# A change to a kernel

A Trainium2 kernel in raw Bass. Each change is traced through the code before it is run; then its result is given, and at the end why.

## The reference

~~~python
import numpy as np
import jax
import jax.numpy as jnp
def _softmax(x, axis=-1):
    return jax.nn.softmax(x, axis=axis)
def _gelu(x):
    return jax.nn.gelu(x, approximate=True)
def _silu(x):
    return jax.nn.silu(x)
def _sigmoid(x):
    return jax.nn.sigmoid(x)
def _layernorm(x, axis=-1, eps=1e-05):
    m = jnp.mean(x, axis=axis, keepdims=True)
    v = jnp.var(x, axis=axis, keepdims=True)
    return (x - m) / jnp.sqrt(v + eps)
def _scatter_add(tgt, idx, src, axis=0):
    return tgt.at[idx].add(src)
def _segment_sum(src, seg, n):
    return jax.ops.segment_sum(src, seg, n)
kernel_name = 'mk_adj_resnorm_d1_adj_r2_59a106'
def setup_inputs(seed: int=0):
    np.random.seed(seed)
    _w = jnp.asarray
    def _rec_inputs():
        import jax
        import jax.numpy as jnp
        _gk = jax.random.key(seed)
        x = -0.000929 + 1 * jax.random.normal(jax.random.fold_in(_gk, 1), (8192, 64), jnp.float32)
        _a = jax.random.bernoulli(jax.random.fold_in(_gk, 2), 0.000488281, (8192, 8192))
        _a = jnp.logical_or(_a, jnp.swapaxes(_a, -1, -2))
        _a = jnp.logical_or(_a, jnp.eye(8192, dtype=bool))
        _af = _a.astype(jnp.float32)
        _af = _af * jax.random.uniform(jax.random.fold_in(_gk, 3), (8192, 8192), jnp.float32, 0.05, 6.10351e-05)
        adj = _af
        return (x, adj)
    x, adj = _rec_inputs()
    def _L0_gnn_setup():
        import jax, jax.numpy as jnp
        import numpy as np
        N, D = (8192, 64)
        key = jax.random.key(seed)
        k1, k2, k3, k4 = jax.random.split(key, 4)
        X = jax.random.normal(k1, (N, D), dtype=jnp.float32)
        A_hat = jax.random.uniform(k2, (N, N), dtype=jnp.float32) / N
        w = jax.random.uniform(k3, (N,), dtype=jnp.float32)
        W_agg = jax.random.normal(k4, (D, D), dtype=jnp.float32) * (1.0 / np.sqrt(D))
        return {'X': X, 'A_hat': A_hat, 'w': w, 'W_agg': W_agg}
    _L0_gnn_all = _L0_gnn_setup()
    _L0_gnn_in = {k: v for k, v in _L0_gnn_all.items() if k in ('w', 'W_agg')}
    del _L0_gnn_all
    return {'x': x, 'adj': adj, 'L0_gnn_w': _L0_gnn_in['w'], 'L0_gnn_W_agg': _L0_gnn_in['W_agg']}
def reference(x, adj, L0_gnn_w, L0_gnn_W_agg):
    import jax
    import jax.numpy as jnp
    def _L0_gnn_ref(X, A_hat, w, W_agg):
        import jax, jax.numpy as jnp
        import numpy as np
        N, D = (8192, 64)
        agg = A_hat @ (X @ W_agg)
        aggregated_term = w[:, None] * jax.nn.relu(agg)
        residual_term = (1.0 - w)[:, None] * X
        return aggregated_term + residual_term
    x = _layernorm(x + _L0_gnn_ref(x, adj, L0_gnn_w, L0_gnn_W_agg), axis=-1)
    return x
_drawn_inputs = setup_inputs
def setup_inputs(seed=0):
    import zlib
    import numpy as np
    out = dict(_drawn_inputs(seed))
    spreads = {}
    factors = {}
    for name, (base, spread) in spreads.items():
        noise = np.random.default_rng([zlib.crc32(name.encode()), seed]).standard_normal(out[name].shape)
        drawn = base * np.exp(spread * noise) if base else spread * noise
        out[name] = jnp.asarray(drawn.astype(out[name].dtype))
    for name, factor in factors.items():
        out[name] = (out[name] * factor).astype(out[name].dtype)
    return out
~~~

## The kernel

This version passes the check below.

~~~python
import concourse.bass as bass
from concourse import mybir
from contextlib import ExitStack
P = 128
D = 64
EPS = 1e-5
HALVES = 1
MAIN_SLOTS = 4
MID_SLOTS = 3
LAST_SLOTS = 1
SUB = 64
MAIN_LOADS = (22, 22, 20)
MID_LOADS = (16, 12, 12, 8, 8, 4, 2, 2)
LAST_LOADS = (10, 12, 12, 10, 7, 5, 4, 2, 2)
def gnn_residual_layernorm(nc, x, adj_main, adj_mid, adj_last, w, w_agg, out):
    fp32 = mybir.dt.float32
    ALU = mybir.AluOpType
    ACT = mybir.ActivationFunctionType
    AX = mybir.AxisListType
    T = x.shape[0] // P
    G = adj_main.shape[0]
    MID, LAST = G, G + 1
    MID_T0 = G * MAIN_SLOTS
    LAST_T0 = MID_T0 + MID_SLOTS
    COLS, MID_COLS = MAIN_SLOTS * P, MID_SLOTS * P
    C = len(MAIN_LOADS)
    SLOT = max(MAIN_LOADS) * COLS
    LAST_AT = T * MID_COLS
    assert SUB == T == sum(MAIN_LOADS) == sum(MID_LOADS) == sum(LAST_LOADS) and LAST_T0 + LAST_SLOTS == T
    assert LAST_AT + T * P <= C * SLOT and LAST_AT > (C - 1) * SLOT
    DVE_PRE = 2
    DVE_GROUP, VAR_STEP = 7, 6
    LAST_STEP0 = DVE_PRE + LAST * DVE_GROUP
    LAST_VAR_STEP = 4
    ctx = ExitStack()
    with ctx:
        def sb(name, shape):
            return ctx.enter_context(nc.sbuf_tensor(name, shape, fp32))
        def psum(name, shape):
            return ctx.enter_context(nc.psum_tensor(name, shape, fp32))
        def sem(name):
            return ctx.enter_context(nc.semaphore(name))
        ring = sb("ring", [P, C * SLOT])
        x_sb = sb("x_sb", [P, T, D])
        res = sb("res", [P, T, D])
        w_sb = sb("w_sb", [P, T])
        two_minus_w = sb("two_minus_w", [P, T])
        wagg2 = sb("wagg2", [P, D])
        eps = sb("eps", [P, 1])
        aggT = sb("aggT", [P, COLS])
        y = sb("y", [P, MAIN_SLOTS, D])
        sq = sb("sq", [P, MAIN_SLOTS, D])
        rowsum = sb("rowsum", [P, MAIN_SLOTS])
        varsum = sb("varsum", [P, MAIN_SLOTS])
        std = sb("std", [P, MAIN_SLOTS])
        rstd = sb("rstd", [P, MAIN_SLOTS])
        y_last = sb("y_last", [P, D])
        rstd_last = sb("rstd_last", [P, 1])
        std_last = sb("std_last", [P, 1])
        stats = sb("stats", [P, 6])
        mv = sb("mv", [P, 2])
        bank = psum("bank", [P, 8, 512])
        acc = bank[:, 0]
        mid_acc = bank[:, 1, 0:MID_COLS]
        last_acc = bank[:, 2, 0:P]
        rows_ps = bank[:, 3, 0:MAIN_SLOTS * D]
        mid_rows = bank[:, 4, 0:MID_SLOTS * D]
        last_rows = bank[:, 5, 0:D]
        loaded = [sem(f"loaded{c}") for c in range(C)]
        mid_loaded = [sem(f"mid_loaded{k}") for k in range(len(MID_LOADS))]
        last_loaded = [sem(f"last_loaded{k}") for k in range(len(LAST_LOADS))]
        slot_free = sem("slot_free")
        x_in, w_in, wagg_in = sem("x_in"), sem("w_in"), sem("wagg_in")
        eps_ready = sem("eps_ready")
        mid_done, last_done = sem("mid_done"), sem("last_done")
        agg_copied = sem("agg_copied")
        rows_done = sem("rows_done")
        dve_step = sem("dve_step")
        std_ready = sem("std_ready")
        out_ready = sem("out_ready")
        stored = sem("stored")
        out_rows = out.rearrange("(p t) d -> p t d", p=P)
        block = ctx.enter_context(nc.Block())
        @block.sync
        def _(sp):
            sp.dma_start(x_sb[:], x.rearrange("(p t) d -> p t d", p=P)).then_inc(x_in, 16)
            sp.dma_start(w_sb[:], w.rearrange("(p t) -> p t", p=P)).then_inc(w_in, 16)
            def main_load(c, load):
                j, n = sum(MAIN_LOADS[:c]), MAIN_LOADS[c]
                sp.dma_start(ring[:, c * SLOT:c * SLOT + n * COLS], load[:, :, j:j + n].rearrange("o q s n -> (o q) (s n)")
                             ).then_inc(loaded[c], 16)
            for c in range(C):
                main_load(c, adj_main[0:1, 0])
            with sp.Fori(1, G) as g:
                for c in range(C):
                    sp.wait_ge(slot_free, g * C + (c + 1 - C))
                    main_load(c, adj_main[bass.ds(g, 1), 0])
            j, freed = 0, 0
            for k, n in enumerate(MID_LOADS):
                while freed * SLOT < (j + n) * MID_COLS:
                    freed += 1
                    sp.wait_ge(slot_free, (G - 1) * C + freed)
                sp.dma_start(ring[:, j * MID_COLS:(j + n) * MID_COLS],
                             adj_mid[0, :, j:j + n].rearrange("q s n -> q (s n)")).then_inc(mid_loaded[k], 16)
                j += n
            sp.wait_ge(slot_free, G * C)
            j = 0
            for k, n in enumerate(LAST_LOADS):
                sp.dma_start(ring[:, LAST_AT + j * P:LAST_AT + (j + n) * P],
                             adj_last[:, j:j + n].rearrange("q s n -> q (s n)")).then_inc(last_loaded[k], 16)
                j += n
            sp.wait_ge(out_ready, LAST)
            sp.dma_start(out_rows[:, 0:LAST_T0], res[:, 0:LAST_T0]).then_inc(stored, 16)
        @block.gpsimd
        def _(pool):
            nc.gpsimd.memset(eps[:], EPS).then_inc(eps_ready, 1)
        @block.tensor
        def _(pe):
            pe.wait_ge(x_in, 16)
            pe.wait_ge(wagg_in, 32)
            def contract(into, at, cols, j0, n):
                for s in range(n):
                    j = j0 + s
                    last = nc.tensor.matmul(into[j % 2 * D:(j % 2 + 1) * D, 0:cols], x_sb[:, j],
                                            ring[:, at + s * cols:at + (s + 1) * cols], start=j < 2, stop=j >= T - 2)
                return last
            def turn_back(rows, n, copied):
                pe.wait_ge(agg_copied, copied)
                for i in range(n):
                    last = nc.tensor.matmul(rows[:, i * D:(i + 1) * D], aggT[:, i * P:(i + 1) * P], wagg2[:], start=True, stop=True)
                last.then_inc(rows_done, 1)
            with pe.Fori(0, G) as g:
                for c in range(C):
                    pe.wait_ge(loaded[c], g * 16 + 16)
                    contract(acc, c * SLOT, COLS, sum(MAIN_LOADS[:c]), MAIN_LOADS[c]).then_inc(slot_free, 1)
                pe.wait_ge(dve_step, g * DVE_GROUP + DVE_PRE)
                turn_back(rows_ps, MAIN_SLOTS, g + 1)
            j = 0
            for k, n in enumerate(MID_LOADS):
                pe.wait_ge(mid_loaded[k], 16)
                last = contract(mid_acc, j * MID_COLS, MID_COLS, j, n)
                j += n
            last.then_inc(mid_done, 1)
            turn_back(mid_rows, MID_SLOTS, MID + 1)
            j = 0
            for k, n in enumerate(LAST_LOADS):
                pe.wait_ge(last_loaded[k], 16)
                last = contract(last_acc, LAST_AT + j * P, P, j, n)
                j += n
            last.then_inc(last_done, 1)
            turn_back(last_rows, LAST_SLOTS, LAST + 1)
        @block.scalar
        def _(act):
            for h in range(2):
                act.dma_start(wagg2[h * D:(h + 1) * D, :], w_agg).then_inc(wagg_in, 16)
            nc.scalar.preload_act_table_set("sqrt_and_others")
            act.wait_ge(eps_ready, 1)
            def std_of(out_std, var, scale, var_step):
                act.wait_ge(dve_step, var_step)
                nc.scalar.activation(out_std, var, ACT.Sqrt, bias=eps[:, 0:1], scale=scale).then_inc(std_ready, 1)
            with act.Fori(0, G) as g:
                act.wait_ge(slot_free, g * C + C)
                nc.scalar.copy(aggT[:], acc).then_inc(agg_copied, 1)
                std_of(std[:], varsum[:], 1.0 / D, g * DVE_GROUP + (DVE_PRE + VAR_STEP))
                act.wait_ge(out_ready, g + 1)
            act.wait_ge(mid_done, 1)
            nc.scalar.copy(aggT[:, 0:MID_COLS], mid_acc).then_inc(agg_copied, 1)
            std_of(std[:, 0:MID_SLOTS], varsum[:, 0:MID_SLOTS], 1.0 / D, MID * DVE_GROUP + (DVE_PRE + VAR_STEP))
            act.wait_ge(last_done, 1)
            nc.scalar.copy(aggT[:, 0:P], last_acc).then_inc(agg_copied, 1)
            std_of(std_last[:], mv[:, 1:2], 1.0, LAST_STEP0 + LAST_VAR_STEP)
            act.wait_ge(out_ready, LAST + 1)
            act.dma_start(out_rows[:, LAST_T0:T], res[:, LAST_T0:T]).then_inc(stored, 16)
            act.wait_ge(stored, 2 * 16)
        @block.vector
        def _(dve):
            def step(instruction, count):
                instruction.then_inc(dve_step, 1)
                dve.wait_ge(dve_step, count)
            def over_row(v):
                return v.rearrange("p (n o) -> p n o", o=1).to_broadcast([P, v.shape[1], D])
            dve.wait_ge(w_in, 16)
            step(nc.vector.tensor_scalar(two_minus_w[:], w_sb[:], -1.0, 2.0, ALU.mult, ALU.add), 1)
            dve.wait_ge(x_in, 16)
            step(nc.vector.tensor_tensor(res[:], x_sb[:], over_row(two_minus_w[:]), ALU.mult), DVE_PRE)
            def normalise(g, t0, n, base):
                v, s, residual = y[:, 0:n], sq[:, 0:n], res[:, bass.ds(t0, n)]
                step(nc.vector.tensor_tensor(v, v, residual, ALU.add), base + 2)
                step(nc.vector.tensor_reduce(rowsum[:, 0:n], v, AX.X, ALU.add), base + 3)
                step(nc.vector.scalar_tensor_tensor(out=v, in0=over_row(rowsum[:, 0:n]), scalar=-1.0 / D, in1=v,
                                                    op0=ALU.mult, op1=ALU.add), base + 4)
                step(nc.vector.tensor_tensor(s, v, v, ALU.mult), base + 5)
                step(nc.vector.tensor_reduce(varsum[:, 0:n], s, AX.X, ALU.add), base + VAR_STEP)
                dve.wait_ge(std_ready, g + 1)
                step(nc.vector.reciprocal(rstd[:, 0:n], std[:, 0:n]), base + DVE_GROUP)
                nc.vector.tensor_tensor(residual, v, over_row(rstd[:, 0:n]), ALU.mult).then_inc(out_ready, 1)
            def weigh(rows, t0, n, base):
                step(nc.vector.scalar_tensor_tensor(out=y[:, 0:n], in0=rows.rearrange("p (n d) -> p n d", d=D), scalar=0.0,
                                                    in1=over_row(w_sb[:, bass.ds(t0, n)]), op0=ALU.max, op1=ALU.mult), base + 1)
            with dve.Fori(0, G) as g:
                base = g * DVE_GROUP + DVE_PRE
                dve.wait_ge(rows_done, g + 1)
                weigh(rows_ps, g * MAIN_SLOTS, MAIN_SLOTS, base)
                normalise(g, g * MAIN_SLOTS, MAIN_SLOTS, base)
            base = MID * DVE_GROUP + DVE_PRE
            dve.wait_ge(rows_done, MID + 1)
            weigh(mid_rows, MID_T0, MID_SLOTS, base)
            normalise(MID, MID_T0, MID_SLOTS, base)
            v, t = y_last[:], LAST_T0
            dve.wait_ge(rows_done, LAST + 1)
            step(nc.vector.tensor_scalar(v, last_rows, 0.0, w_sb[:, t:t + 1], ALU.max, ALU.mult), LAST_STEP0 + 1)
            step(nc.vector.tensor_tensor(v, v, res[:, t], ALU.add), LAST_STEP0 + 2)
            step(nc.vector.bn_stats(stats[:], v), LAST_STEP0 + 3)
            step(nc.vector.bn_aggr(mv[:], stats[:]), LAST_STEP0 + LAST_VAR_STEP)
            dve.wait_ge(std_ready, LAST + 1)
            step(nc.vector.reciprocal(rstd_last[:], std_last[:]), LAST_STEP0 + 5)
            nc.vector.tensor_scalar(res[:, t], v, mv[:, 0:1], rstd_last[:, 0:1], ALU.subtract, ALU.mult).then_inc(out_ready, 1)
def kernel(x, adj, L0_gnn_w, L0_gnn_W_agg):
    import numpy as np
    import concourse.bacc as bacc
    from concourse.bass_utils import run_bass_kernel_spmd
    n = x.shape[0]
    t = n // P
    c = t // SUB
    g = (t - MID_SLOTS - LAST_SLOTS) // MAIN_SLOTS
    mid_t0 = g * MAIN_SLOTS
    last_t0 = mid_t0 + MID_SLOTS
    a = np.asarray(adj).reshape(P, t, P, t)
    main = a[:, :mid_t0].reshape(P, g, MAIN_SLOTS // HALVES, HALVES, P, c, SUB).transpose(1, 5, 4, 6, 3, 2, 0)
    mid = a[:, mid_t0:last_t0].reshape(P, MID_SLOTS // HALVES, HALVES, P, c, SUB).transpose(4, 3, 5, 2, 1, 0)
    last = a[:, last_t0:].reshape(P, LAST_SLOTS // HALVES, HALVES, P, t).transpose(3, 4, 2, 1, 0)
    arrays = {
        "x_dram": np.ascontiguousarray(x),
        "adj_main_dram": np.ascontiguousarray(main).reshape(g, c, P, SUB, MAIN_SLOTS * P),
        "adj_mid_dram": np.ascontiguousarray(mid).reshape(c, P, SUB, MID_SLOTS * P),
        "adj_last_dram": np.ascontiguousarray(last).reshape(P, t, LAST_SLOTS * P),
        "w_dram": np.ascontiguousarray(L0_gnn_w),
        "w_agg_dram": np.ascontiguousarray(L0_gnn_W_agg),
    }
    nc = bacc.Bacc("TRN2", target_bir_lowering=False, num_devices=1)
    args = [nc.dram_tensor(name, v.shape, mybir.dt.from_np(v.dtype), kind="ExternalInput").ap() for name, v in arrays.items()]
    out = nc.dram_tensor("out_dram", x.shape, mybir.dt.float32, kind="ExternalOutput").ap()
    gnn_residual_layernorm(nc, *args, out)
    r = run_bass_kernel_spmd(nc, [arrays], core_ids=[0])
    return r.results[0]["out_dram"]
~~~

## The check

Each version is built for the chip and then run in the instruction-level simulator with its race detector on. The run must end, and the outputs must be finite and agree with the reference within bounds. A version can fail by a data race, a semaphore race, a deadlock, NaN or inf, wrong values, a read of memory that it has not written, or a refusal by the build. The simulator fills memory that was never written with NaN and refuses most reads of bytes that still belong to an earlier tile.

## Change 1, to the kernel above

~~~diff
--- before.py
+++ after.py
@@ -81,39 +81,37 @@
         stored = sem("stored")
         out_rows = out.rearrange("(p t) d -> p t d", p=P)
         block = ctx.enter_context(nc.Block())
-        @block.sync
-        def _(sp):
-            sp.dma_start(x_sb[:], x.rearrange("(p t) d -> p t d", p=P)).then_inc(x_in, 16)
-            sp.dma_start(w_sb[:], w.rearrange("(p t) -> p t", p=P)).then_inc(w_in, 16)
+        @block.gpsimd
+        def _(pool):
+            nc.gpsimd.memset(eps[:], EPS).then_inc(eps_ready, 1)
+            pool.dma_start(x_sb[:], x.rearrange("(p t) d -> p t d", p=P)).then_inc(x_in, 16)
+            pool.dma_start(w_sb[:], w.rearrange("(p t) -> p t", p=P)).then_inc(w_in, 16)
             def main_load(c, load):
                 j, n = sum(MAIN_LOADS[:c]), MAIN_LOADS[c]
-                sp.dma_start(ring[:, c * SLOT:c * SLOT + n * COLS], load[:, :, j:j + n].rearrange("o q s n -> (o q) (s n)")
+                pool.dma_start(ring[:, c * SLOT:c * SLOT + n * COLS], load[:, :, j:j + n].rearrange("o q s n -> (o q) (s n)")
                              ).then_inc(loaded[c], 16)
             for c in range(C):
                 main_load(c, adj_main[0:1, 0])
-            with sp.Fori(1, G) as g:
+            with pool.Fori(1, G) as g:
                 for c in range(C):
-                    sp.wait_ge(slot_free, g * C + (c + 1 - C))
+                    pool.wait_ge(slot_free, g * C + (c + 1 - C))
                     main_load(c, adj_main[bass.ds(g, 1), 0])
             j, freed = 0, 0
             for k, n in enumerate(MID_LOADS):
                 while freed * SLOT < (j + n) * MID_COLS:
                     freed += 1
-                    sp.wait_ge(slot_free, (G - 1) * C + freed)
-                sp.dma_start(ring[:, j * MID_COLS:(j + n) * MID_COLS],
+                    pool.wait_ge(slot_free, (G - 1) * C + freed)
+                pool.dma_start(ring[:, j * MID_COLS:(j + n) * MID_COLS],
                              adj_mid[0, :, j:j + n].rearrange("q s n -> q (s n)")).then_inc(mid_loaded[k], 16)
                 j += n
-            sp.wait_ge(slot_free, G * C)
+            pool.wait_ge(slot_free, G * C)
             j = 0
             for k, n in enumerate(LAST_LOADS):
-                sp.dma_start(ring[:, LAST_AT + j * P:LAST_AT + (j + n) * P],
+                pool.dma_start(ring[:, LAST_AT + j * P:LAST_AT + (j + n) * P],
                              adj_last[:, j:j + n].rearrange("q s n -> q (s n)")).then_inc(last_loaded[k], 16)
                 j += n
-            sp.wait_ge(out_ready, LAST)
-            sp.dma_start(out_rows[:, 0:LAST_T0], res[:, 0:LAST_T0]).then_inc(stored, 16)
-        @block.gpsimd
-        def _(pool):
-            nc.gpsimd.memset(eps[:], EPS).then_inc(eps_ready, 1)
+            pool.wait_ge(out_ready, LAST)
+            pool.dma_start(out_rows[:, 0:LAST_T0], res[:, 0:LAST_T0]).then_inc(stored, 16)
         @block.tensor
         def _(pe):
             pe.wait_ge(x_in, 16)
~~~

### Trace

1. The diff, in order.
- Hunk a: the `@block.sync` function becomes `@block.gpsimd`. It opens with the existing memset of `eps` (increments `eps_ready`), then issues the loads of `x_sb` (`x_in`) and `w_sb` (`w_in`).
- Hunk b: `main_load`, the first C loads and the loop `Fori(1, G)` move to `pool`. They touch `ring`, `loaded[c]` and `slot_free`.
- Hunk c: the mid loads, the last loads and the bulk store move to `pool`. They touch `ring`, `mid_loaded`, `last_loaded`, `slot_free`, `out_ready`, `res`, `out` and `stored`.
- Hunk d: the old `@block.gpsimd` function is removed. SP is left with no work.

2. Constants. T = 64, G = (64-3-1)/4 = 15, MID = 15, LAST = 16, MID_T0 = 60, LAST_T0 = 63. COLS = 512, MID_COLS = 384, C = 3, SLOT = 22*512 = 11264. LAST_AT = 64*384 = 24576. No size, tile or bank changed, so no space sum is needed for growth. Could software descriptor generation take SBUF that the kernel occupies? `ring` is 3*11264*4 = 135168 B per partition. x_sb and res are 16384 B each, aggT 2048, y and sq 1024 each, and the rest are under 2 KiB. The total is near 174000 B, against about 208 KiB left after the descriptor scratch has been taken out. The scratch does not meet the tensors.

3. Is each moved DMA legal from the Pool queue? The Trainium skill's DMA page ties transposes to SP/ACT, and gives Pool casts, accumulates and plain copies. Every moved transfer is a plain fp32 copy between DRAM and SBUF, with no PSUM end. `load[:, :, j:j + n].rearrange("o q s n -> (o q) (s n)")` has o = 1, so it gives 128 rows by n*512 contiguous elements, matching `ring[:, c * SLOT:c * SLOT + n * COLS]`. For c = 0 that is 11264 elements, or 45056 B per row; for c = 2 it is 20*512 = 10240. SBUF partitions come from dim 0 only. The shapes agree.

4. Can the descriptor rings overflow? Rows are contiguous runs: 128 runs for a main load, 128 for x (16384 B each), 128 for w (256 B each), 128 per mid or last load. Even if a 45056 B row were cut into 4 KiB pieces it would be 11 per row, 1408 per load, or 88 per DMA engine. No element-by-element pattern appears anywhere. The largest burst without a semaphore wait at the start is x, w and three main loads: a few hundred runs uncut. The nine last loads are another 9*128 = 1152 runs, with 72 data pairs per engine. At 16 B each, 1152 is 18 KiB spread over 16 partitions. Nothing here is near a 16 KiB per partition carveout.

5. Does the dynamic slice work in a Pool loop? `with pool.Fori(1, G) as g` and `adj_main[bass.ds(g, 1), 0]` use the loop value of the issuing engine, and the waits `pool.wait_ge(slot_free, g * C + (c + 1 - C))` use the same engine's value. No leftover `sp` name remains in the function: `main_load` calls `pool.dma_start`, and the loops, waits and store all name `pool`. The builder's handling of a register offset on this queue is not printed; the DMA page does put direct and indirect DMAs on it.

6. Ring reuse, first trip. g = 1, c = 0 waits for slot_free >= 1. PE increments slot_free after the contraction of slot 0 of g = 0, itself after `pe.wait_ge(loaded[c], g * 16 + 16)`, i.e. 16. The new load then takes loaded[0] from 16 to 32. Middle trip g = 7, c = 1: the wait is 21+2-3 = 20, the 20th contraction, which is g = 6, c = 1 (6*3+2 = 20). Last trip g = 14, c = 2: the wait is 42, and g = 13, c = 2 is increment 42. Each load follows the last read of its slot.

7. Could two loads in flight share one semaphore, so that 16 partial increments mix? A second load on loaded[c] starts only after PE consumed the first, which needed all 16. Mid and last loads have a semaphore each. With all 16 engines posting +1 on the software path, 16 still means that all data landed. That suspicion fails.

8. Mid loads. k = 0: 16*384 = 6144, so freed = 1 and the wait is 42+1 = 43. k = 1: 28*384 = 10752 < 11264, no new wait. k = 2: 40*384 = 15360, so freed = 2, wait 44. k = 3: 48*384 = 18432; k = 4: 56*384 = 21504, both below 22528. k = 5: 60*384 = 23040, freed = 3, wait 45. k = 7 ends at 24576. Last loads start at 24576 after slot_free >= 45 and end at 24576+8192 = 32768 < 33792. They share no columns with the mid loads, so concurrent flight is harmless.

9. Does the move produce a cycle? Pool now performs the memset first, with no wait ahead of it, so `eps_ready` reaches 1 and ACT goes on. The weights are loaded by ACT itself. PE needs x_in and wagg_in; DVE needs w_in and x_in. Pool's waits need slot_free from PE. In the loop PE needs agg_copied from ACT and dve_step from DVE, which in turn need std_ready and rows_done; none waits on an instruction that Pool places behind its own blocked wait. Loads for g+1 depend only on contractions of g, which come before `turn_back`. For the last, Pool waits out_ready >= 16, after all loads are issued; DVE reaches 16 at the end of mid, which needs no later Pool work. The chain ends.

10. The memset and the DMAs beside it: `eps` has its own bytes, read by neither DMA. The GpSimd cores are unordered among themselves, but no moved DMA depends on the memset; ACT waits for its semaphore.

11. The shared port: a DVE two-port instruction may hold off descriptor writing. DVE ends that instruction and then releases the lock, even when its next instruction is a wait, so the result is delay only.

12. The store: `pool.wait_ge(out_ready, LAST)` is met by the mid normalise's increment, after res[:, 60:63] is written; main rows are earlier on DVE with out_ready on each completion. DVE writes res[:, 63] later, outside `res[:, 0:LAST_T0]`. `stored` takes 16 from Pool and 16 from ACT, and ACT waits for 32, the whole sum, so mixed arrival cannot satisfy it early. Whether the builder objects to one semaphore fed by both a software and a hardware queue is not shown; the Trainium skill states no such refusal, and advises one dedicated semaphore that starts at 0, which it does.

13. Weighing. The riskiest new access is the register-offset main load from Pool into a reused ring slot; `pool.wait_ge(slot_free, g * C + (c + 1 - C))` closes its ordering. What stays open is builder acceptance of that load and of `stored` fed from two kinds of queue. No printed line shows a fault, so the forecast is a pass, likely with slower issue.

Verdict before the run: it passes the check (chance of passing: 85 in 100).

### Result

The version failed with a semaphore race.

~~~text
SemaphoreRace: Activation (I-394) increments semaphore 132:stored from 16 to 32 and is not ordered after Pool (I-500)'s wait for it >= 16, which can be met by Pool (I-111) (incremented it to 16) and also by this update: on hardware the wait may pass after either.
~~~

## Trying a fix

The message names semaphore `stored`. Pool's I-111 raises it to 16, likely the moved `res[:, 0:LAST_T0]` store; Activation's I-394, likely the `res[:, LAST_T0:T]` store, raises it from 16 to 32. I-500 is a Pool wait for at least 16, and no printed Pool line waits on `stored`, so the build likely adds it to drain Pool's own DMAs at the block's end. ACT issues its store after `out_ready` reaches 17, without waiting for Pool's wait or for Pool's store to complete, so either increment may satisfy that wait. The change set this off by moving the store to Pool. A repair must leave only Pool's increments on the drained semaphore. Two semaphores do this without serialising the stores. Pool's other DMA semaphores have no second issuer.

~~~diff
--- before.py
+++ after.py
@@ -80,4 +80,5 @@
         out_ready = sem("out_ready")
         stored = sem("stored")
+        bulk_stored = sem("bulk_stored")
         out_rows = out.rearrange("(p t) d -> p t d", p=P)
         block = ctx.enter_context(nc.Block())
@@ -112,5 +113,5 @@
                 j += n
             pool.wait_ge(out_ready, LAST)
-            pool.dma_start(out_rows[:, 0:LAST_T0], res[:, 0:LAST_T0]).then_inc(stored, 16)
+            pool.dma_start(out_rows[:, 0:LAST_T0], res[:, 0:LAST_T0]).then_inc(bulk_stored, 16)
         @block.tensor
         def _(pe):
@@ -170,5 +171,6 @@
             act.wait_ge(out_ready, LAST + 1)
             act.dma_start(out_rows[:, LAST_T0:T], res[:, LAST_T0:T]).then_inc(stored, 16)
-            act.wait_ge(stored, 2 * 16)
+            act.wait_ge(bulk_stored, 16)
+            act.wait_ge(stored, 16)
         @block.vector
         def _(dve):
~~~

Pool alone feeds `bulk_stored` and ACT alone feeds `stored`, so a Pool wait for 16 can count only Pool's store. ACT waits for both, and Pool's store needs only `out_ready` at 16, so no cycle appears. One semaphore more stays below the 256 on the core, of which some are reserved. The remaining risk is another build-added wait on a semaphore such as `loaded[c]`, whose increments all come from Pool in a chain ordered through `slot_free`. A pass is likely. Chance of passing: 90 in 100.

The patched version passed the check.

The run confirms that a semaphore for each store removes the race; the patched version was not run on a chip. The patch cures the fault: no store waits for the other, and every moved load and store stays on Pool. I-111 and I-394 are the two stores, since the bulk store is the only printed Pool instruction that raises `stored`, and the `res[:, LAST_T0:T]` store the only one on ACT. What added I-500 remains a guess. No other printed place needs mending.

## Why change 1 failed

The deciding rule: an increment that a wait for at least a count did not count is safe if it is ordered after the wait, or after the increments that the wait counted. ACT's increment was ordered after neither.

In the passing kernel SP issued the first store, and the only printed wait on `stored` was `act.wait_ge(stored, 2 * 16)`, which needs both increments in full.

The Trainium skill's DMA page says that two DMAs in flight on one semaphore can fill each other's count, so Pool's wait could pass early on a chip. ACT's wait for 32 still covered both stores, and what follows Pool's wait is not shown, so damage to the output is unsettled.

The trace in hindsight. Step 12 went wrong. It says that one dedicated semaphore that starts at 0 is advised, "which it does". `stored` was not dedicated: it was raised by two stores on different queues, which may both be in flight, since Pool's needs only `out_ready` >= 16 and ACT's follows at 17.

The step tested only ACT's wait for 32, where "mixed arrival cannot satisfy it early" is true. Pool's wait for 16 is unprinted, so missing that line is no fault. The shared counter was printed, though, and the move changed which engine owned half of it.

Step 7 asked the right question, whether two loads in flight could share one semaphore, and answered it correctly for the loads; for the two stores, step 12 put it only to ACT's wait. Step 13 left `stored` open only as a possible build refusal, not as a race. The patched version keeps the loads and their semaphores as they were and passed. The counts in steps 6 and 8 hold on recounting.

To carry over. When a DMA moves to the Pool queue, check whether its completion semaphore is also raised by a DMA from another engine, since a wait for one DMA's 16 can be met by the other's. Give each its own semaphore.
